# A change to a kernel

A Trainium2 kernel in raw Bass. Each change is traced through the code before it is run; then its result is given, and at the end why.

## The inputs

From the reference program:

~~~python
kernel_name = 'mk_prb_d1_jaxref_r4_1e84d6'
_drawn_inputs = setup_inputs
def setup_inputs(seed: int=0):
    np.random.seed(seed)
    _w = jnp.asarray
    def _L0_attn_setup():
        import jax, jax.numpy as jnp
        import numpy as np
        N_HEADS = 16
        HEAD_DIM = 64
        ROPE_THETA = 10000.0
        EPS = 1e-06
        def _rmsnorm(x, w):
            rms = jnp.sqrt(jnp.mean(jnp.square(x), axis=-1, keepdims=True) + EPS)
            return x / rms * w
        def _rope(x, cos, sin):
            x1, x2 = jnp.split(x, 2, axis=-1)
            return jnp.concatenate([x1 * cos - x2 * sin, x1 * sin + x2 * cos], axis=-1)
        key = jax.random.key(seed)
        ks = jax.random.split(key, 3)
        B, T, C = (2, 512, 256)
        x = jax.random.normal(ks[0], (B, T, C), dtype=jnp.float32)
        wqkv = jax.random.normal(ks[1], (3 * N_HEADS * HEAD_DIM, C), dtype=jnp.float32) * C ** (-0.5)
        wo = jax.random.normal(ks[2], (C, N_HEADS * HEAD_DIM), dtype=jnp.float32) * (N_HEADS * HEAD_DIM) ** (-0.5)
        q_norm_w = jnp.ones((HEAD_DIM,), dtype=jnp.float32)
        k_norm_w = jnp.ones((HEAD_DIM,), dtype=jnp.float32)
        return {'x': x, 'wqkv': wqkv, 'wo': wo, 'q_norm_w': q_norm_w, 'k_norm_w': k_norm_w}
    _L0_attn_in = _L0_attn_setup()
    def _L0_ffn_setup():
        import jax, jax.numpy as jnp
        import numpy as np
        B, S, H, E = (2, 2048, 256, 8)
        SCALE = 0.5
        key = jax.random.key(seed)
        k1, k2 = jax.random.split(key)
        x = jax.random.normal(k1, (B, S, H), dtype=jnp.float32)
        gate_w = jax.random.normal(k2, (E, H), dtype=jnp.float32) * 0.02
        coeff = SCALE * (1.0 + 0.05 * jnp.arange(E, dtype=jnp.float32))
        expert_w = coeff[:, None, None] * jnp.eye(H, dtype=jnp.float32)
        return {'x': x, 'gate_w': gate_w, 'expert_w': expert_w}
    _L0_ffn_in = _L0_ffn_setup()
    _d = {'L0_attn_x': _L0_attn_in['x'], 'L0_attn_wqkv': _L0_attn_in['wqkv'], 'L0_attn_wo': _L0_attn_in['wo'], 'L0_attn_q_norm_w': _L0_attn_in['q_norm_w'], 'L0_attn_k_norm_w': _L0_attn_in['k_norm_w'], 'L0_ffn_gate_w': _L0_ffn_in['gate_w'], 'L0_ffn_expert_w': _L0_ffn_in['expert_w']}
    _x0 = _d['L0_attn_x']
    _d['L0_attn_x'] = jax.random.normal(jax.random.fold_in(jax.random.key(seed), 1), (16, 512, 256), dtype=_x0.dtype)
    del _x0
    return _d
def setup_inputs(seed=0):
    import zlib
    import numpy as np
    out = dict(_drawn_inputs(seed))
    spreads = {'L0_attn_q_norm_w': (1.0, 0.6), 'L0_attn_k_norm_w': (1.0, 0.6)}
    factors = {}
    for name, (base, spread) in spreads.items():
        noise = np.random.default_rng([zlib.crc32(name.encode()), seed]).standard_normal(out[name].shape)
        drawn = base * np.exp(spread * noise) if base else spread * noise
        out[name] = jnp.asarray(drawn.astype(out[name].dtype))
    for name, factor in factors.items():
        out[name] = (out[name] * factor).astype(out[name].dtype)
    return out
~~~

## The kernel

This version passes the check below. Parts that the changes do not touch are left out, as marked.

~~~python
from contextlib import ExitStack
from functools import lru_cache
import numpy as np
import concourse.bass as bass
from concourse import mybir
from concourse.alu_op_type import AluOpType as ALU
ACT = mybir.ActivationFunctionType
AX = mybir.AxisListType
F32 = mybir.dt.float32
F32R = mybir.dt.float32r
BF16 = mybir.dt.bfloat16
U32 = mybir.dt.uint32
I32 = mybir.dt.int32
P = 128
HEADS = 16
D = 64
HEADS_OF_PAIR = 2
PAIRS = HEADS // HEADS_OF_PAIR
SCALE = D ** -0.5
# ... lines 20 to 22 left out
TERMS = ((0, 0), (0, 1), (1, 0))
ITEMS = (1, 3, 2, 0)
BANKS = 4
GROUP = 2
DEPTH = 3
# ... lines 28 to 34 stand in the diff
    def __init__(self, eng):
        self.eng, self.n = eng, {}
    def __call__(self, sem, by=1):
        self.n[sem] = self.n.get(sem, 0) + by
        return self.n[sem]
def block_program(nc, x, wqkv_t, wo_t, norm_w, rope_cos, rope_sin, expert_t, out):
    B, T, C = x.shape
    NT = T // P
    NC = C // P
    E = expert_t.shape[2]
    PW = 2 * D
    U = B * PAIRS
    G = B // GROUP
    GT = GROUP * NT
    NS = GT + E - 1
    assert PW == P and E == PAIRS and C == 2 * P and T == 512 and B % GROUP == 0 and GROUP == 2
    x_rows = x.rearrange("b (t p) c -> b p t c", p=P)
    out_rows = out.rearrange("b (t p) c -> b p t c", p=P)
    with ExitStack() as ctx:
        def sb(name, shape, dt=F32):
            return ctx.enter_context(nc.sbuf_tensor(name, shape, dt))
        def sem(name):
            return ctx.enter_context(nc.semaphore(name))
# ... lines 58 to 62 left out
        ident = sb("ident", [P, P])
        ident_b = sb("ident_b", [P, P], BF16)
        mask_b = sb("mask_b", [P, P], BF16)
        ident_x = sb("ident_x", [P, P], BF16)
        mask_x = sb("mask_x", [P, P], BF16)
# ... lines 68 to 72 left out
        before = sb("before", [P, E, E])
# ... lines 74 to 90 left out
        earlier = sb("earlier", [P, E, E])
# ... lines 92 to 112 left out
        q_t = sb("q_t", [P, 2, T], F32R)
        k_t = sb("k_t", [P, 2, T], F32R)
        prob = sb("prob", [P, 2, sum(range(1, NT + 1)) * P])
        prob_t = sb("prob_t", [P, 2, NT, T])
        neg_max = sb("neg_max", [P, NT, 2])
        row_sum = sb("row_sum", [P, 2, NT, 2])
        sum_inv = sb("sum_inv", [P, NT, 2])
# ... lines 120 to 123 left out
        ps_s = [ctx.enter_context(nc.psum_tensor(f"ps_s{i}", [P, 2, 512], F32)) for i in range(2)]
        ps_g = [ctx.enter_context(nc.psum_tensor(f"ps_g{i}", [P, 512], F32)) for i in range(BANKS)]
# ... lines 126 to 134 left out
        s_w_free = sem("s_w_free")
# ... lines 136 to 147 left out
        s_products = sem("s_products")
        s_rot = sem("s_rot")
        s_scaled = sem("s_scaled")
# ... lines 151 to 164 stand in the diff
        s_onehot = sem("s_onehot")
        s_rank = sem("s_rank")
        s_rank_taken = sem("s_rank_taken")
# ... lines 168 to 187 left out
        s_y_last = [sem(f"s_y_last{i}") for i in range(GROUP)]
# ... lines 189 to 194 left out
        def live(u):
            return 0 <= u < U
        def pair_of(u):
            return u % PAIRS
        def batch_of(u):
            return u // PAIRS
        def gate_cols(u):
            return E if pair_of(u) == 0 else 0
        def tile(t):
            return slice(t * P, (t + 1) * P)
        def width(k):
            return (ITEMS[k] + 1) * P
        def turns_x(u):
            return pair_of(u) == XT_PAIR and 0 <= batch_of(u) and batch_of(u) + 1 < B
        def ranks_in(u):
            return batch_of(u) // GROUP if live(u) and u % (GROUP * PAIRS) == PAIRS - 1 else None
# ... lines 211 to 213 left out
        def sorted_tiles(u):
            found = []
            for g in range(G):
                for s in range(NS):
# ... lines 218 to 233 stand in the diff
            if not 3 <= u < U + 3:
                return None
            return divmod(u - 3, 2)
        def prob_at(k):
            return sum(width(n) for n in range(k))
        def narrow(k):
            return ITEMS[k] <= 1
# ... lines 241 to 276 stand in the diff
            return NC if u < -1 else uses_until(u - 1) + len(uses(u - 1))
# ... lines 278 to 286 stand in the diff
            return (slice(0, 2), slice(2, NT)) if b == B - 1 else (slice(0, NT),)
        def scatters(u):
            for n in range(3):
                g = slots_in(u - 1 - n)
                if g is not None and g < G - 1:
                    return g, range(3 * n, min(3 * n + 3, GT))
            for n in range(2):
                g = slots_in(u - n)
                if g == G - 1:
                    return g, range(NT * n, NT * n + NT)
            return None
        def gathers(u):
            found = []
            for n in range(2):
                b = back_in(u - n)
                if b is not None and b < B - GROUP:
                    found.append((b, range(2 * n, 2 * n + 2)))
                elif b is not None and n == 0:
                    found.append((b, range(NT)))
# ... lines 306 to 310 left out
        def loads(i, of=2):
# ... lines 312 to 314 left out
        def weight_chunks():
            stop = (0, E + 3 * PW, E + PAIRS * 3 * PW // 2, E + PAIRS * 3 * PW)
            places = ((0, 0), (0, stop[1]), (0, 2 * stop[1]), (0, stop[1] + stop[2]), (1, 0), (2, 0))
            for n, (to, at) in enumerate(places):
                c, first, last = n % NC, stop[n // NC], stop[n // NC + 1]
# ... lines 320 to 323 left out
        def _(sp):
            sp.dma_start(xin[:, :, :], x_rows[0]).then_inc(s_x_first, 16)
            for n, (dst, src, raw) in enumerate(weight_chunks()):
                if n == 2:
                    for dst, table in ((nw[:, :, :], norm_w), (t_cos[:, :, 0, :], rope_cos), (t_sin[:, :, 0, :], rope_sin)):
                        sp.dma_start(dst, table).then_inc(s_consts_pool, 16)
# ... lines 330 to 356 left out
            def unit(u):
# ... lines 358 to 374 left out
                if b is not None:
                    for n, rows in enumerate(row_parts(b)):
                        sp.wait_ge(s_y_added, b + 1 + n)
                        sp.dma_start(out_rows[b][:, rows, :], acc[:, b % 4, rows, :]).then_inc(s_out_stored[b % 2], 16)
# ... lines 379 to 383 left out
        def _(pool):
# ... lines 385 to 410 left out
            pool.affine_select(out=mask_x[:, D:P], in_=mask_x[:, D:P], compare_op=ALU.is_ge, fill=MASKED,
                               base=0, pattern=[[-1, D]], channel_multiplier=1).then_inc(s_pool_self, 1)
# ... lines 413 to 423 left out
            def rotate(u, t):
                cos, sin, rot = [y.rearrange("p (h two d) -> p h two d", two=2, d=D // 2)
                                 for y in (qk_cos[:, t % 2, :], qk_sin[:, t % 2, :], qk_rot[:, t, :])]
                pool.wait_ge(s_products, NT * u + t + 1)
                for a in range(2):
                    r = pool.tensor_tensor(rot[:, :, a, :], cos[:, :, a, :], sin[:, :, 1 - a, :], ALU.add)
                r.then_inc(s_rot, 1)
            def scale(u, ts):
                pool.wait_ge(s_sums, NT * u + ts[-1] + 1)
                pool.tensor_tensor(rms_inv[:, ts[0]:ts[-1] + 1, :], ss[:, ts[0]:ts[-1] + 1, :], neg_half[:, :, :],
                                   ALU.pow).then_inc(s_pool_self, 1)
                pool.wait_ge(s_pool_self, seen(s_pool_self))
                for t in ts:
                    rot = qk_rot[:, t, :].rearrange("p (n d) -> p n d", d=D)
                    r = pool.tensor_tensor(rot, rot, rms_inv[:, t, :].unsqueeze(2).to_broadcast([P, 4, D]), ALU.mult)
                return r
# ... lines 440 to 446 left out
            def gather_rows(b, ts):
                g, half = divmod(b, GROUP)
                for n in range(2):
                    pool.wait_ge(s_y_stored[n], 16 * ((NS * (g + 1) + 1 - n) // 2))
                if 1 <= b < B - GROUP:
                    pool.wait_ge(s_y_added, b)
                for t in ts:
                    at = slot_i[:, g % 2, half * NT + t:half * NT + t + 1]
                    pool.indirect_dma_start(gathered(b)[:, t, :], None, y_dram[g % 2],
# ... lines 456 to 466 stand in the diff
                if live(u) and pair_of(u) == STATS_PAIR and batch_of(u) + 1 < B:
                    row_deviations(batch_of(u) + 1)
                if scatters(u):
# ... lines 470 to 475 stand in the diff
            for table in (t_cos, t_sin):
                r = pool.tensor_copy(table[:, :, 1, :], table[:, :, 0, :])
            r.then_inc(s_pool_self, 1)
            pool.wait_ge(s_pool_self, seen(s_pool_self))
            for table in (t_cos, t_sin):
                for t in range(NT):
                    r = pool.tensor_tensor(table[:, t, :, :], table[:, t, :, :], nw[:, :, :], ALU.mult)
# ... lines 483 to 486 left out
        def _(act):
            def take_xt(b):
                for c in range(NC):
                    act.wait_ge(s_xt, NC * b + c + 1)
                    act.activation(xn_t[:, 0, c, :], ps_g[xt_bank(b, c)][:, :], ACT.Copy).then_inc(s_xt_hi, 1)
            def take_qkv(u, t):
                gate = gate_cols(u)
                ps = ps_g[qkv_bank(u, t)][:, gate:]
                n = NT * u + t
                act.wait_ge(s_qkv, n + 1)
                if n >= 2:
                    act.wait_ge(s_sums, n - 1)
# ... lines 499 to 534 stand in the diff
                act.wait_ge(s_we_loaded[n % 2], loads(n))
                if n >= 2:
                    act.wait_ge(s_we_stored[n % 2], loads(n - 2))
                act.activation(w_tile[:, n % 2, 0, :, :], we_raw[:, n % 2, :, :], ACT.Copy).then_inc(s_split_hi, 1)
            def take_o(u):
                act.wait_ge(s_o, u + 1)
                act.activation(o_t[:, 0, u % 4, :], ps_g[g_bank(u + 1, "o")][:, :], ACT.Copy).then_inc(s_o_hi, 1)
            def take_xs(u, i):
                act.wait_ge(s_xs_t, i + 1)
                act.activation(x_cols_s[:, i % DEPTH, 0, :, :].rearrange("p c t -> p (c t)"), ps_g[g_bank(u, f"xs{i}")][:, 0:C],
                               ACT.Copy).then_inc(s_xs_hi, 1)
            def take_ys(u, i):
                act.wait_ge(s_expert, i + 1)
                if i >= 2:
# ... lines 549 to 599 stand in the diff
                act.activation(dst[:, 0, :], raw, ACT.Copy).then_inc(s_w_hi, 1)
            high_weights(0)
            high_weights(1)
            take_xt(0)
# ... lines 604 to 606 left out
        def _(pe):
            until = [() for _ in range(BANKS)]
            def bank(i, *released):
                for sem, n in until[i]:
                    pe.wait_ge(sem, n)
                until[i] = released
                return ps_g[i]
            def product(ps, lhs, rhs, parts):
                for c in parts:
                    for a, b in TERMS:
                        r = pe.matmul(ps, lhs(a, c), rhs(b, c), start=(c == parts[0] and (a, b) == TERMS[0]),
                                      stop=(c == parts[-1] and (a, b) == TERMS[-1]))
                return r
            def transpose_xn(b):
                pe.wait_ge(s_xn_pe, b + 1)
                for c in range(NC):
                    ps = bank(xt_bank(b, c), (s_xt_lo, NC * b + c + 1))
                    for t in range(NT):
                        r = pe.transpose(ps[:, tile(t)], xn[:, b % GROUP, t, tile(c)], ident[:, :])
                    r.then_inc(s_xt, 1)
            def qkv(u, t):
                b, gate = batch_of(u), gate_cols(u)
                at = E - gate + pair_of(u) * 3 * PW
                if pair_of(u) == 0 and t == 0:
                    pe.wait_ge(s_xt_lo, NC * (b + 1))
                if u in (1, PAIRS // 2) and t == 0:
                    pe.wait_ge(s_w_free, 4 if u == 1 else 6)
                n = NT * u + t
                product(bank(qkv_bank(u, t), (s_products, n + 1))[:, 0:gate + 3 * PW], lambda a, c: xn_t[:, a, c, tile(t)],
                        lambda w, c: w_qkv[:, w, c, at:at + gate + 3 * PW], range(NC)).then_inc(s_qkv, 1)
            def transpose_xs(u, i):
                pe.wait_ge(s_xs_loaded[i % DEPTH], loads(i, DEPTH))
                ps = bank(g_bank(u, f"xs{i}"), (s_xs_lo, i + 1))
# ... lines 640 to 642 left out
            def expert(u, i):
                pe.wait_ge(s_xs_lo, i + 1)
                pe.wait_ge(s_w_tile[i % DEPTH], loads(i, DEPTH))
                product(bank(g_bank(u, f"ex{i}"), (s_ys, i + 1))[:, 0:C], lambda a, c: x_cols_s[:, i % DEPTH, a, c, :],
                        lambda w, c: w_tile[:, i % DEPTH, w, c, :], range(NC)).then_inc(s_expert, 1)
            def ranks(u):
                g, n = ranks_in(u), (GT + 1) * E
                pe.wait_ge(s_onehot, GROUP * (g + 1))
                ps = bank(g_bank(u, "rank"), (s_rank_taken, g + 1))
                pe.matmul(ps[:, 0:n], tri_b[:, :], onehot_b[:, :], start=True, stop=False, skip_group_check=True)
                for back in range(1, GT + 1):
                    r = pe.matmul(ps[:, back * E:n], ones_b[:, :], onehot_b[:, 0:n - back * E], start=False,
                                  stop=(back == GT), skip_group_check=True)
                r.then_inc(s_rank, 1)
            def project(u):
                group, half = projection(u)
                pe.wait_ge(s_o_lo, 2 * group + 2)
                pe.wait_ge(s_wo_split, pair_of(2 * group) + 2)
                ps = bank(g_bank(u, "proj"), (s_proj_added, u - 2))
                for t in (2 * half, 2 * half + 1):
                    r = product(ps[:, (t % 2) * C:(t % 2 + 1) * C], lambda a, n: o_t[:, a, (2 * group + n) % 4, tile(t)],
                                lambda w, n: w_out[:, w, pair_of(2 * group + n), :], range(2))
                r.then_inc(s_proj, 1)
            def transpose_qk(u):
                pe.wait_ge(s_scaled, u + 1)
                for n in range(2):
                    ps = bank(qk_bank(u, n), (s_qk_lo, 2 * u + n + 1))
# ... lines 670 to 708 stand in the diff
                        rows = slice(h * D, (h + 1) * D)
                        r = pe.matmul(ps[rows, j * P:], v[:, u % 3, j, rows], prob_t[:, h, j, j * P:],
# ... lines 711 to 755 stand in the diff
            for u in units:
                unit(u)
        @block.vector
        def _(dve):
# ... lines 760 to 773 left out
            def normalise_x(b):
# ... lines 775 to 777 left out
                if b >= GROUP:
                    dve.wait_ge(s_scattered, 16 * GT * (b // GROUP))
# ... lines 780 to 783 left out
            def take_xt(b):
                for c in range(NC):
                    dve.wait_ge(s_xt_hi, NC * b + c + 1)
                    dve.tensor_tensor(xn_t[:, 1, c, :], ps_g[xt_bank(b, c)][:, :],
                                      xn_t[:, 0, c, :].bitcast(F32), ALU.subtract).then_inc(s_xt_lo, 1)
            def start_rows(b):
                if b >= 4:
                    dve.wait_ge(s_out_stored[b % 2], loads(b - 4))
                dve.tensor_tensor(acc[:, b % 4, :, :], xin[:, :, :], xn[:, b % GROUP, :, :], ALU.add).then_inc(s_x_free, 1)
            def choose(b):
# ... lines 794 to 801 left out
                at = b % GROUP * NT
# ... lines 803 to 832 left out
            def take_xs(u, i):
                dve.wait_ge(s_xs_hi, i + 1)
                dve.tensor_tensor(x_cols_s[:, i % DEPTH, 1, :, :].rearrange("p c t -> p (c t)"),
                                  ps_g[g_bank(u, f"xs{i}")][:, 0:C],
                                  x_cols_s[:, i % DEPTH, 0, :, :].rearrange("p c t -> p (c t)").bitcast(F32), ALU.subtract)\
                    .then_inc(s_xs_lo, 1)
            def add_experts(b, rows):
                dve.wait_ge(*back_sem(b))
                dve.wait_ge(s_proj_added, PAIRS * b + (PAIRS if rows.stop == NT else PAIRS - 1))
# ... lines 842 to 849 left out
            def rope_products(u, t):
# ... lines 851 to 854 left out
                src = ps_g[qkv_bank(u, t)][:, gate:gate + 2 * PW].rearrange("p (n h d) -> p n h d", n=2, h=2)
                for dst, table in ((qk_cos, t_cos), (qk_sin, t_sin)):
                    r = dve.tensor_tensor(dst[:, t % 2, :].rearrange("p (n h d) -> p n h d", n=2, h=2), src,
                                          table[:, t, :, :].unsqueeze(2).to_broadcast([P, 2, 2, D]), ALU.mult)
                r.then_inc(s_products, 1)
                dve.tensor_reduce(ss[:, t, :], qk_sq[:, t % 2, :, :], AX.X, ALU.add).then_inc(s_sums, 1)
            def take_qk(u):
                for n, dst in enumerate((k_t, q_t)):
                    dve.wait_ge(s_qk_hi, 2 * u + n + 1)
# ... lines 864 to 883 stand in the diff
                    .then_inc(s_o_lo, 1)
            def take_projection(u):
                group, half = projection(u)
                b, i = batch_of(2 * group), g_bank(u, "proj")
                rows = slice(2 * half, 2 * half + 2)
                dve.wait_ge(s_proj, u - 2)
                if u >= 5:
                    dve.wait_ge(s_proj_added, u - 4)
# ... lines 892 to 908 stand in the diff
                    row_stats(batch_of(u) + 1)
                if slots_in(u) == G - 1:
                    find_slots(slots_in(u))
# ... lines 912 to 914 left out
                if live(u) and pair_of(u) == START_PAIR:
                    start_rows(batch_of(u))
                if live(u + 1) and pair_of(u) == CHOOSE_PAIR and u > 0:
                    choose(batch_of(u) + 1)
                if slots_in(u) is not None and slots_in(u) < G - 1:
                    find_slots(slots_in(u))
                if slots_in(u - 1) is not None and slots_in(u - 1) < G - 1:
# ... lines 922 to 952 stand in the diff
                    split_weights(u)
            def low_weights(n):
                dst, src, raw = tuple(weight_chunks())[n]
                dve.wait_ge(s_w_hi, n + 1)
                dve.tensor_tensor(dst[:, 1, :], raw, dst[:, 0, :].bitcast(F32), ALU.subtract)\
                    .then_inc(s_w_free, 1)
# ... lines 959 to 961 left out
            low_weights(0)
            low_weights(1)
            take_xt(0)
            dve.wait_ge(s_iota_dve, 1)
            own(dve.tensor_scalar(thresholds[:, :], tile_no[:, 0:GT], float(P), None, ALU.mult))
# ... lines 967 to 969 left out
def rope_tables(T, half):
# ... lines 971 to 975 left out
def kernel(**inputs):
# ... lines 977 to 979 left out
    B, T, C = x.shape
# ... lines 981 to 1004 left out
~~~

## The check

Each version is built for the chip and then run in the instruction-level simulator with its race detector on. The run must end, and the outputs must be finite and agree with the reference within bounds. A version can fail by a data race, a semaphore race, a deadlock, NaN or inf, wrong values, a read of memory that it has not written, or a refusal by the build. The simulator fills memory that was never written with NaN and refuses most reads of bytes that still belong to an earlier tile. The race detector takes semaphore waits and drains, with what follows from them, as order. Queue order serves between TensorE's matmuls and transposes, except in the row-tile case below; on another engine it does not order a compute instruction's write after an earlier compute instruction's read, whatever the distance. It also counts as data races, when nothing orders them, two engines on one PSUM bank and 32-partition quadrant, reads included; two matmuls from different row tiles of one tiling mode into one bank and quadrant; and two Pool instructions in which different Q7 cores both read or both write the same 16 partitions, the cores being counted from each operand's start partition. A wait on an engine's compute instruction covers its earlier compute instructions. Most reads of SBUF or PSUM bytes last written under another tensor's name are refused, padding included.

## Change 1, to the kernel above

~~~diff
--- before.py
+++ after.py
@@ -28,7 +28,7 @@
 LAST = (1, 1, 1, 2, 2, 2, 3, 3, 3, 4, 4, 4, 5, 5, 5)
 STATS_PAIR = 4
 NORM_PAIR = 5
-XT_PAIR = 6
+XT_PAIR = 5
 START_PAIR = 1
 CHOOSE_PAIR = 7
 class Seen:
@@ -151,14 +151,13 @@
         s_qk_t = sem("s_qk_t")
         s_qk_hi = sem("s_qk_hi")
         s_qk_lo = sem("s_qk_lo")
-        s_scores = sem("s_scores")
-        s_max = sem("s_max")
-        s_prob = sem("s_prob")
-        s_pt = sem("s_pt")
-        s_prob_t = sem("s_prob_t")
-        s_inv = sem("s_inv")
-        s_narrow = sem("s_narrow")
-        s_wide = sem("s_wide")
+        s_scores = [sem(f"s_scores{k}") for k in range(NT)]
+        s_max = [sem(f"s_max{k}") for k in range(NT)]
+        s_prob = [sem(f"s_prob{k}") for k in range(NT)]
+        s_inv = [sem(f"s_inv{n}") for n in range(2)]
+        s_scaled_prob = [sem(f"s_scaled_prob{k}") for k in range(NT)]
+        s_pt = [sem(f"s_pt{k}") for k in range(NT)]
+        s_prob_t = [sem(f"s_prob_t{k}") for k in range(NT)]
         s_o = sem("s_o")
         s_o_hi = sem("s_o_hi")
         s_o_lo = sem("s_o_lo")
@@ -218,16 +217,20 @@
                     if u == (U - 6 + LAST[s] if g == G - 1 else min(U - 6, g * GROUP * PAIRS + 13 + s)):
                         found.append(g * NS + s)
             return tuple(found)
+        def tiles_now(u):
+            return sorted_tiles(u) if u >= U - 6 else ()
+        def tiles_before(u):
+            return sorted_tiles(u - 1) if u - 1 < U - 6 else ()
         def back_in(u):
             for b in range(B):
                 g, half = divmod(b, GROUP)
-                if u == (U + half if g == G - 1 else g * GROUP * PAIRS + 28 + 3 * half):
+                if u == (U + half if g == G - 1 else g * GROUP * PAIRS + (29 if g < G - 2 else 28) + 3 * half):
                     return b
             return None
         def added_in(u):
             for b in range(B):
                 g, half = divmod(b, GROUP)
-                if u == (U + 1 + half if g == G - 1 else min(U, g * GROUP * PAIRS + 30 + 3 * half)):
+                if u == (U + 1 + half if g == G - 1 else min(U, g * GROUP * PAIRS + (31 if g < G - 2 else 30) + 3 * half)):
                     return b
             return None
         def projection(u):
@@ -241,36 +244,41 @@
         def pt_parts(k):
             return ((0, 2),) if narrow(k) else ((0, 1), (1, 2))
         def pt_count(u, k, part):
-            return sum(len(pt_parts(n)) for n in range(NT)) * u + sum(len(pt_parts(n)) for n in range(k)) + part + 1
+            return len(pt_parts(k)) * u + part + 1
         @lru_cache(None)
         def uses(u):
             found = []
-            tiles = sorted_tiles(u)
+            now = tiles_now(u)
+            if live(u):
+                found += ["s"]
+            found += [f"ex{i}" for i in tiles_before(u)]
             if live(u - 1):
-                found += ["pt2.0", "pt2.1", "pt3.0"]
-            found += [f"xs{i}" for i in tiles[0:2]]
-            if live(u + 1):
-                found += ["qkv3"]
+                found += ["pt3.0"]
+            found += [f"xs{i}" for i in sorted_tiles(u)[0:2]]
+            if live(u + 2):
+                found += ["qkv0"]
             if live(u - 1):
                 found += ["o"]
-            found += [f"ex{i}" for i in tiles[0:1]] + [f"xs{i}" for i in tiles[2:3]]
-            found += [f"ex{i}" for i in tiles[1:3]]
-            if turns_x(u):
-                found += ["xt0", "xt1"]
+            found += [f"ex{i}" for i in now[0:1]] + [f"xs{i}" for i in now[2:3]]
+            if live(u + 2):
+                found += ["qkv1"]
+            if live(u):
+                found += ["pt1.0"]
             if projection(u):
                 found += ["proj"]
+            found += [f"ex{i}" for i in now[1:3]]
+            if live(u):
+                found += ["pt0.0", "pt1.1"]
             if live(u + 1):
                 found += ["kt", "qt"]
             if live(u + 2):
-                found += ["qkv0"]
-            if live(u):
-                found += ["pt0.0"]
-            if live(u + 2):
-                found += ["qkv1", "qkv2"]
+                found += ["qkv2", "qkv3"]
+            if turns_x(u):
+                found += ["xt0", "xt1"]
             if ranks_in(u) is not None:
                 found += ["rank"]
             if live(u):
-                found += ["pt1.0", "pt1.1"]
+                found += ["pt2.0", "pt2.1"]
             return tuple(found)
         @lru_cache(None)
         def uses_until(u):
@@ -278,9 +286,16 @@
         def g_bank(u, use):
             return (uses_until(u) + uses(u).index(use)) % BANKS
         def qkv_bank(u, t):
-            return g_bank(u - 1 if t >= 3 else u - 2, f"qkv{t}")
+            return g_bank(u - 2, f"qkv{t}")
         def qk_bank(u, n):
             return g_bank(u - 1, ("kt", "qt")[n])
+        def pt_bank(u, k, part):
+            return g_bank(u + 1 if k == 3 else u, f"pt{k}.{part}")
+        def score_ps(u, k):
+            if k == 0:
+                return ps_g[g_bank(u, "s")][:, :].rearrange("p (h w) -> p h w", h=HEADS_OF_PAIR)
+            at = 3 * P if k == 3 else 0
+            return ps_s[k // 2][:, :, at:at + width(k)]
         def xt_bank(b, c):
             return g_bank((b - 1) * PAIRS + XT_PAIR, f"xt{c}") if b else c
         def row_parts(b):
@@ -456,11 +471,6 @@
                                             bass.IndirectOffsetOnAxis(ap=at, axis=0)).then_inc(back_sem(b)[0], 16)
             def unit(u):
                 if live(u + 1):
-                    if u >= 0:
-                        pool.wait_ge(s_qk_t, 2 * (u + 1))
-                    rotate(u + 1, 0)
-                    rotate(u + 1, 1)
-                    scale(u + 1, (0, 1))
                     rotate(u + 1, 2)
                     rotate(u + 1, 3)
                     scale(u + 1, (2, 3)).then_inc(s_scaled, 1)
@@ -470,6 +480,12 @@
                     scatter_rows(*scatters(u))
                 for b, ts in gathers(u):
                     gather_rows(b, ts)
+                if live(u + 2):
+                    if live(u + 1):
+                        pool.wait_ge(s_qk_t, 2 * (u + 2))
+                    rotate(u + 2, 0)
+                    rotate(u + 2, 1)
+                    scale(u + 2, (0, 1))
             row_deviations(0)
             pool.wait_ge(s_consts_pool, 48)
             pool.tensor_scalar(nw[:, 0, :], nw[:, 0, :], SCALE * D, None, ALU.mult)
@@ -499,36 +515,39 @@
                 act.activation(qk_sq[:, t % 2, :, 0:D], ps[:, 0:2 * PW].rearrange("p (n d) -> p n d", d=D), ACT.Square)
                 if gate:
                     act.activation(scores_g[:, t, :], ps_g[qkv_bank(u, t)][:, 0:E], ACT.Copy).then_inc(s_gate, 1)
+                if u >= 3:
+                    act.wait_ge(s_o, u - 2)
                 act.activation(v[:, u % 3, t, :], ps[:, 2 * PW:3 * PW], ACT.Copy).then_inc(s_v, 1)
-            def take_qk(u):
-                for n, dst in enumerate((k_t, q_t)):
-                    act.wait_ge(s_qk_t, 2 * u + n + 1)
-                    act.activation(dst[:, 0, :], ps_g[qk_bank(u, n)][:, :], ACT.Copy).then_inc(s_qk_hi, 1)
+            def take_qk(u, n):
+                act.wait_ge(s_qk_t, 2 * u + n + 1)
+                act.activation((k_t, q_t)[n][:, 0, :], ps_g[qk_bank(u, n)][:, :], ACT.Copy).then_inc(s_qk_hi, 1)
             def softmax(u, k):
-                i, w, n = ITEMS[k], width(k), NT * u + k
-                act.wait_ge(s_max, n + 1)
-                if n == 0:
+                w = width(k)
+                act.wait_ge(s_max[k], u + 1)
+                if k >= 2:
+                    act.wait_ge(s_max[5 - k], u + 1)
+                if k == 3 and u >= 1:
+                    act.wait_ge(s_pt[3], pt_count(u - 1, 3, 0))
+                if u == 0 and k == 0:
                     act.wait_ge(s_w_free, 6)
                 for h in range(HEADS_OF_PAIR):
-                    r = act.activation(prob[:, h, prob_at(k):prob_at(k) + w], ps_s[n % 2][:, h, 0:w], ACT.Exp, bias=neg_max[:, i, h:h + 1],
-                                       scale=1.0, accum_out=row_sum[:, u % 2, k, h:h + 1])
-                    r.then_inc(s_prob, 1)
-            def take_pt(u, k):
+                    r = act.activation(prob[:, h, prob_at(k):prob_at(k) + w], score_ps(u, k)[:, h, :], ACT.Exp,
+                                       bias=neg_max[:, ITEMS[k], h:h + 1], scale=1.0, accum_out=row_sum[:, u % 2, k, h:h + 1])
+                r.then_inc(s_prob[k], 1)
+            def take_pt(u, k, part):
                 i, w = ITEMS[k], width(k)
-                if u == 0 and k == 0:
-                    act.wait_ge(s_w_free, 4)
-                for part, (h0, h1) in enumerate(pt_parts(k)):
-                    act.wait_ge(s_pt, pt_count(u, k, part))
-                    act.activation(prob_t[:, h0:h1, 0:i + 1, tile(i)],
-                                   ps_g[g_bank(u + k // 2, f"pt{k}.{part}")][:, 0:(h1 - h0) * w].rearrange("p (h j q) -> p h j q",
-                                                                                                 h=h1 - h0, q=P),
-                                   ACT.Copy).then_inc(s_prob_t, 1)
+                h0, h1 = pt_parts(k)[part]
+                act.wait_ge(s_pt[k], pt_count(u, k, part))
+                act.activation(prob_t[:, h0:h1, 0:i + 1, tile(i)],
+                               ps_g[pt_bank(u, k, part)][:, 0:(h1 - h0) * w].rearrange("p (h j q) -> p h j q", h=h1 - h0, q=P),
+                               ACT.Copy).then_inc(s_prob_t[k], 1)
             def scale_probs(u, k):
-                n, w = NT * u + k, width(k)
-                act.wait_ge(s_inv, 2 * u + k // 2 + 1)
+                w = width(k)
+                act.wait_ge(s_inv[k // 2], u + 1)
                 for h in range(HEADS_OF_PAIR):
-                    r = act.activation(prob[:, h, prob_at(k):prob_at(k) + w], prob[:, h, prob_at(k):prob_at(k) + w], ACT.Copy, scale=sum_inv[:, k, h:h + 1])
-                r.then_inc(s_narrow, 1)
+                    r = act.activation(prob[:, h, prob_at(k):prob_at(k) + w], prob[:, h, prob_at(k):prob_at(k) + w], ACT.Copy,
+                                       scale=sum_inv[:, k, h:h + 1])
+                r.then_inc(s_scaled_prob[k], 1)
             def split_weights(n):
                 act.wait_ge(s_wo_loaded, 16)
                 act.activation(w_out[:, 0, n, :], wo_raw[:, n, :], ACT.Copy)
@@ -549,51 +568,64 @@
                     act.wait_ge(s_y_stored[i % 2], loads(i - 2))
                 act.activation(y_rows_s[:, i % 2, :], ps_g[g_bank(u, f"ex{i}")][:, 0:C], ACT.Copy).then_inc(s_ys, 1)
             def unit(u):
-                tiles = sorted_tiles(u)
+                now = tiles_now(u)
                 if live(u - 1):
-                    take_pt(u - 1, 2)
-                    take_pt(u - 1, 3)
-                for i in tiles[0:2]:
+                    take_pt(u - 1, 2, 1)
+                    scale_probs(u - 1, 3)
+                if live(u):
+                    softmax(u, 0)
+                for i in tiles_before(u):
+                    take_ys(u, i)
+                if live(u - 1):
+                    take_pt(u - 1, 3, 0)
+                if live(u):
+                    softmax(u, 1)
+                for i in sorted_tiles(u)[0:2]:
                     take_xs(u, i)
-                if live(u + 1):
-                    take_qkv(u + 1, 3)
-                if live(u):
-                    softmax(u, 0)
-                    softmax(u, 1)
+                if live(u):
+                    softmax(u, 3)
+                if u == -1:
+                    high_weights(2)
+                    high_weights(3)
+                if live(u + 2):
+                    take_qkv(u + 2, 0)
                 if live(u - 1):
                     take_o(u - 1)
+                for i in now[0:1]:
+                    take_ys(u, i)
+                for i in now[2:3]:
+                    take_xs(u, i)
+                if live(u):
+                    scale_probs(u, 0)
+                if live(u + 2):
+                    take_qkv(u + 2, 1)
+                if live(u):
+                    if u == 0:
+                        act.wait_ge(s_w_free, 4)
+                    take_pt(u, 1, 0)
+                    softmax(u, 2)
+                for i in now[1:3]:
+                    take_ys(u, i)
+                if live(u):
+                    take_pt(u, 0, 0)
+                if live(u + 1):
+                    take_qk(u + 1, 0)
+                if live(u):
+                    take_pt(u, 1, 1)
+                if live(u + 1):
+                    take_qk(u + 1, 1)
                 if u == -1:
-                    for n in range(2, 6):
-                        high_weights(n)
-                for i in tiles[0:1]:
-                    take_ys(u, i)
-                for i in tiles[2:3]:
-                    take_xs(u, i)
-                if live(u):
-                    scale_probs(u, 0)
+                    high_weights(4)
+                    high_weights(5)
+                if live(u + 2):
+                    take_qkv(u + 2, 2)
+                    take_qkv(u + 2, 3)
                 if turns_x(u):
                     take_xt(batch_of(u) + 1)
-                for i in tiles[1:3]:
-                    take_ys(u, i)
                 if 0 <= u < E:
                     split_weights(u)
-                if live(u + 1):
-                    take_qk(u + 1)
-                if live(u):
-                    softmax(u, 2)
-                if live(u + 2):
-                    take_qkv(u + 2, 0)
-                if live(u):
-                    take_pt(u, 0)
-                if live(u + 2):
-                    take_qkv(u + 2, 1)
-                if live(u):
-                    softmax(u, 3)
-                if live(u + 2):
-                    take_qkv(u + 2, 2)
-                if live(u):
-                    scale_probs(u, 3)
-                    take_pt(u, 1)
+                if live(u):
+                    take_pt(u, 2, 0)
             def high_weights(n):
                 dst, src, raw = tuple(weight_chunks())[n]
                 act.wait_ge(w_loaded[n], 16)
@@ -670,39 +702,60 @@
                     for t in range(NT):
                         r = pe.transpose(ps[:, tile(t)], qk_rot[:, t, tile(1 - n)], ident[:, :])
                     r.then_inc(s_qk_t, 1)
-            def scores(u, k0):
-                n0 = NT * u + k0
-                if k0 == 0:
-                    pe.wait_ge(s_qk_lo, 2 * (u + 1))
-                if n0 >= 2:
-                    pe.wait_ge(s_prob, 2 * n0)
+            def scores(u):
+                pe.wait_ge(s_qk_lo, 2 * (u + 1))
+                if u >= 1:
+                    for k in range(NT):
+                        pe.wait_ge(s_prob[k], u)
+                bank(g_bank(u, "s"), (s_prob[0], u + 1))
+                def mask(h, k, half, first):
+                    ident_h, mask_h = (ident_b, mask_b) if h == half else (ident_x, mask_x)
+                    rows, at = slice(h * D, (h + 1) * D), ITEMS[k] * P
+                    pe.matmul(score_ps(u, k)[:, h, at + half * D:at + P], ident_h[rows, :], mask_h[rows, half * D:P],
+                              start=first, stop=False, skip_group_check=True)
+                def term(h, k, m, first, last):
+                    (a, b), rows = TERMS[m], slice(h * D, (h + 1) * D)
+                    return pe.matmul(score_ps(u, k)[:, h, first:last], q_t[rows, a, tile(ITEMS[k])], k_t[rows, b, first:last],
+                                     start=False, stop=(m == 2), skip_group_check=True)
                 for half in range(2):
-                    for n in (n0, n0 + 1):
-                        at = ITEMS[n - NT * u] * P
+                    mask(0, 0, half, half == 0)
+                    mask(1, 1, half, half == 0)
+                for half in range(2):
+                    mask(0, 1, half, half == 0)
+                    mask(1, 2, half, half == 0)
+                for half in range(2):
+                    mask(0, 2, half, half == 0)
+                    mask(1, 3, half, False)
+                for half in range(2):
+                    mask(0, 3, half, False)
+                    mask(1, 0, half, False)
+                for m in range(3):
+                    term(0, 1, m, 0, 2 * P)
+                    term(1, 0, m, 0, 2 * P)
+                for m in range(3):
+                    term(0, 1, m, 2 * P, 4 * P)
+                    term(1, 1, m, 0, 2 * P)
+                for m in range(3):
+                    last = term(0, 0, m, 0, 2 * P), term(1, 1, m, 2 * P, 4 * P)
+                for k, r in enumerate(last):
+                    r.then_inc(s_scores[k], 1)
+                for k in (2, 3):
+                    for m in range(3):
                         for h in range(HEADS_OF_PAIR):
-                            ident_h, mask_h = (ident_b, mask_b) if h == half else (ident_x, mask_x)
-                            rows = slice(h * D, (h + 1) * D)
-                            pe.matmul(ps_s[n % 2][:, h, at + half * D:at + P], ident_h[rows, :], mask_h[rows, half * D:P],
-                                      start=(half == 0), stop=False, skip_group_check=True)
-                for n in (n0, n0 + 1):
-                    i, w = ITEMS[n - NT * u], width(n - NT * u)
-                    for m, (a, b) in enumerate(TERMS):
-                        for h in range(HEADS_OF_PAIR):
-                            rows = slice(h * D, (h + 1) * D)
-                            r = pe.matmul(ps_s[n % 2][:, h, 0:w], q_t[rows, a, tile(i)], k_t[rows, b, 0:w],
-                                          start=False, stop=(m == 2), skip_group_check=True)
-                    r.then_inc(s_scores, 1)
-            def transpose_probs(u, k):
-                n = NT * u + k
-                pe.wait_ge(s_narrow if narrow(k) else s_wide, 2 * u + k // 2 + 1)
-                for part, (h0, h1) in enumerate(pt_parts(k)):
-                    ps = bank(g_bank(u + k // 2, f"pt{k}.{part}"), (s_prob_t, pt_count(u, k, part)))
-                    for h in range(h0, h1):
-                        for j in range(ITEMS[k] + 1):
-                            r = pe.transpose(ps[:, tile((h - h0) * (ITEMS[k] + 1) + j)], prob[:, h, prob_at(k) + j * P:prob_at(k) + (j + 1) * P], ident[:, :])
-                    r.then_inc(s_pt, 1)
+                            r = term(h, k, m, 0, width(k))
+                    r.then_inc(s_scores[k], 1)
+            def transpose_probs(u, k, part):
+                h0, h1 = pt_parts(k)[part]
+                pe.wait_ge(s_scaled_prob[k], u + 1)
+                ps = bank(pt_bank(u, k, part), (s_prob_t[k], pt_count(u, k, part)))
+                for h in range(h0, h1):
+                    for j in range(ITEMS[k] + 1):
+                        r = pe.transpose(ps[:, tile((h - h0) * (ITEMS[k] + 1) + j)],
+                                         prob[:, h, prob_at(k) + j * P:prob_at(k) + (j + 1) * P], ident[:, :])
+                r.then_inc(s_pt[k], 1)
             def values(u):
-                pe.wait_ge(s_prob_t, pt_count(u, NT - 1, 0))
+                for k in range(NT):
+                    pe.wait_ge(s_prob_t[k], pt_count(u, k, len(pt_parts(k)) - 1))
                 ps = bank(g_bank(u + 1, "o"), (s_o_lo, u + 1))
                 for j in range(NT):
                     for h in range(HEADS_OF_PAIR):
@@ -711,45 +764,46 @@
                                       start=(j == 0), stop=(j == NT - 1), skip_group_check=True)
                 r.then_inc(s_o, 1)
             def unit(u):
-                tiles = sorted_tiles(u)
-                if live(u):
-                    scores(u, 0)
+                now = tiles_now(u)
+                if live(u):
+                    scores(u)
+                for i in tiles_before(u):
+                    expert(u, i)
                 if live(u - 1):
-                    transpose_probs(u - 1, 2)
-                    transpose_probs(u - 1, 3)
-                for i in tiles[0:2]:
+                    transpose_probs(u - 1, 3, 0)
+                for i in sorted_tiles(u)[0:2]:
                     transpose_xs(u, i)
-                if live(u + 1):
-                    qkv(u + 1, 3)
+                if live(u + 2):
+                    qkv(u + 2, 0)
                 if live(u - 1):
                     values(u - 1)
-                for i in tiles[0:1]:
+                for i in now[0:1]:
                     expert(u, i)
-                for i in tiles[2:3]:
+                for i in now[2:3]:
                     transpose_xs(u, i)
-                if projection(u) and not tiles and not turns_x(u):
+                if live(u + 2):
+                    qkv(u + 2, 1)
+                if live(u):
+                    transpose_probs(u, 1, 0)
+                if projection(u):
                     project(u)
-                if live(u):
-                    scores(u, 2)
-                for i in tiles[1:3]:
+                for i in now[1:3]:
                     expert(u, i)
-                if turns_x(u):
-                    transpose_xn(batch_of(u) + 1)
-                if projection(u) and (tiles or turns_x(u)):
-                    project(u)
+                if live(u):
+                    transpose_probs(u, 0, 0)
+                    transpose_probs(u, 1, 1)
                 if live(u + 1):
                     transpose_qk(u + 1)
                 if live(u + 2):
-                    qkv(u + 2, 0)
-                if live(u):
-                    transpose_probs(u, 0)
-                if live(u + 2):
-                    qkv(u + 2, 1)
                     qkv(u + 2, 2)
+                    qkv(u + 2, 3)
+                if turns_x(u):
+                    transpose_xn(batch_of(u) + 1)
                 if ranks_in(u) is not None:
                     ranks(u)
                 if live(u):
-                    transpose_probs(u, 1)
+                    transpose_probs(u, 2, 0)
+                    transpose_probs(u, 2, 1)
             pe.wait_ge(s_masks_pe, 1)
             transpose_xn(0)
             pe.wait_ge(s_w_free, 2)
@@ -864,20 +918,22 @@
                     dve.tensor_tensor(dst[:, 1, :], ps_g[qk_bank(u, n)][:, :], dst[:, 0, :].bitcast(F32), ALU.subtract)\
                         .then_inc(s_qk_lo, 1)
             def row_max(u, k):
-                i, w = ITEMS[k], width(k)
-                dve.wait_ge(s_scores, NT * u + k + 1)
-                dve.tensor_reduce(neg_max[:, i, :], ps_s[(NT * u + k) % 2][:, :, 0:w], AX.X, ALU.max, negate=True).then_inc(s_max, 1)
-            def scale_probs(u, k0):
-                dve.wait_ge(s_prob, 2 * (NT * u + k0 + 2))
-                dve.reciprocal(sum_inv[:, k0:k0 + 2, :], row_sum[:, u % 2, k0:k0 + 2, :]).then_inc(s_inv, 1)
-                dve.wait_ge(s_inv, 2 * u + k0 // 2 + 1)
-                for k in (k0, k0 + 1):
+                dve.wait_ge(s_scores[k], u + 1)
+                if k >= 2:
+                    dve.wait_ge(s_scores[5 - k], u + 1)
+                dve.tensor_reduce(neg_max[:, ITEMS[k], :], score_ps(u, k), AX.X, ALU.max, negate=True).then_inc(s_max[k], 1)
+            def scale_probs(u, n):
+                for k in (2 * n, 2 * n + 1):
+                    dve.wait_ge(s_prob[k], u + 1)
+                dve.reciprocal(sum_inv[:, 2 * n:2 * n + 2, :], row_sum[:, u % 2, 2 * n:2 * n + 2, :]).then_inc(s_inv[n], 1)
+                dve.wait_ge(s_inv[n], u + 1)
+                for k in (2 * n, 2 * n + 1):
                     if not narrow(k):
-                        n, w = NT * u + k, width(k)
+                        w = width(k)
                         for h in range(HEADS_OF_PAIR):
-                            r = dve.tensor_scalar(prob[:, h, prob_at(k):prob_at(k) + w], prob[:, h, prob_at(k):prob_at(k) + w], sum_inv[:, k, h:h + 1], None,
-                                                  ALU.mult)
-                        r.then_inc(s_wide, 1)
+                            r = dve.tensor_scalar(prob[:, h, prob_at(k):prob_at(k) + w], prob[:, h, prob_at(k):prob_at(k) + w],
+                                                  sum_inv[:, k, h:h + 1], None, ALU.mult)
+                        r.then_inc(s_scaled_prob[k], 1)
             def take_o(u):
                 dve.wait_ge(s_o_hi, u + 1)
                 dve.tensor_tensor(o_t[:, 1, u % 4, :], ps_g[g_bank(u + 1, "o")][:, :], o_t[:, 0, u % 4, :].bitcast(F32), ALU.subtract)\
@@ -892,17 +948,17 @@
                 dve.tensor_tensor(acc[:, b % 4, rows, :], ps_g[i][:, :].rearrange("p (t c) -> p t c", c=C),
                                   acc[:, b % 4, rows, :], ALU.add).then_inc(s_proj_added, 1)
             def unit(u):
-                tiles = sorted_tiles(u)
+                now = tiles_now(u)
+                if live(u + 1):
+                    rope_products(u + 1, 3)
                 if live(u):
                     row_max(u, 0)
                     row_max(u, 1)
-                for i in tiles[0:2]:
-                    take_xs(u, i)
-                if live(u + 1):
-                    rope_products(u + 1, 3)
+                    row_max(u, 3)
+                    row_max(u, 2)
                 if u == -1:
-                    for n in range(2, 6):
-                        low_weights(n)
+                    low_weights(2)
+                    low_weights(3)
                 if live(u) and batch_of(u) + 1 < B and pair_of(u) == NORM_PAIR:
                     normalise_x(batch_of(u) + 1)
                 if live(u) and batch_of(u) + 1 < B and pair_of(u) == STATS_PAIR:
@@ -922,31 +978,33 @@
                     find_tiles(slots_in(u - 1))
                 if live(u):
                     scale_probs(u, 0)
-                for i in tiles[2:3]:
+                for i in sorted_tiles(u)[0:2]:
                     take_xs(u, i)
+                if live(u + 2):
+                    rope_products(u + 2, 0)
                 if live(u - 1):
                     take_o(u - 1)
-                if live(u):
-                    row_max(u, 2)
-                if turns_x(u):
-                    take_xt(batch_of(u) + 1)
+                for i in now[2:3]:
+                    take_xs(u, i)
+                if live(u + 2):
+                    rope_products(u + 2, 1)
                 if projection(u):
                     take_projection(u)
                 b = added_in(u)
                 if b is not None:
                     for rows in row_parts(b):
                         add_experts(b, rows)
+                if live(u):
+                    scale_probs(u, 1)
                 if live(u + 1):
                     take_qk(u + 1)
-                if live(u):
-                    row_max(u, 3)
-                if live(u + 2):
-                    rope_products(u + 2, 0)
-                    rope_products(u + 2, 1)
-                if live(u):
-                    scale_probs(u, 2)
+                if u == -1:
+                    low_weights(4)
+                    low_weights(5)
                 if live(u + 2):
                     rope_products(u + 2, 2)
+                if turns_x(u):
+                    take_xt(batch_of(u) + 1)
                 if ranks_in(u) is not None:
                     take_rank(u)
                 if 0 <= u < E:
~~~

### Trace

1. Hunks in order.
 - `XT_PAIR` goes 6→5.
 - Scalar softmax semaphores become lists, per item except `s_inv`, which has one per pair of items, and `s_narrow`/`s_wide` become `s_scaled_prob[k]`.
 - `tiles_now`/`tiles_before` are added; `back_in`/`added_in` move by one for g < G-2.
 - `uses` is reordered and gains "s". `score_ps` puts item 0 of both heads in one `ps_g` bank and items 2 and 3 in `ps_s[1]`.
 - Pool: rotations 0 and 1 move to the unit two ahead.
 - ACT: `softmax`, `take_pt`, `scale_probs` are rekeyed, the unit is reordered, and v gains a wait on `s_o`.
 - PE: `scores` is rewritten for all four items; the unit is reordered.
 - DVE: `row_max`, `scale_probs` are rekeyed and the unit is reordered.

2. Geometry. `ITEMS=(1,3,2,0)` gives widths 256, 512, 384, 128. Item 1 is `ps_s[0][:, h, 0:512]`, one bank per head. Item 2 is columns 0:384 and item 3 is 384:512 of `ps_s[1]`, bank h. Item 0 is 2×256 columns of a single `ps_g` bank, call it S. Everything fits its bank.

3. Does the rotation match the issue order? The steady unit has s, pt3.0, qkv0, o, qkv1, pt1.0, proj, pt0.0, pt1.1, kt, qt, qkv2, qkv3, pt2.0, pt2.1. PE issues exactly that. Predecessors four back: s←qkv2, pt3.0←qkv3(u+1), freed by `rope_products(u+1, 3)` at the head of the DVE unit; qkv0←pt2.0, o←pt2.1, freed by `take_pt(u - 1, 2, 1)` at the head of the ACT unit; qkv1←s (`s_prob[0]`), qt←proj, pt2.1←qt. No cycle. At u=-2, `uses_until` is NC=2 and qkv0..3 take banks 2,3,0,1.

4. Late units. With three tiles: s, pt3, xs0, xs1, qkv0, o, ex0, xs2, qkv1. ex0 follows xs0, freed by DVE `take_xs` after `scale_probs(u, 0)`, which needs only softmax 0 and 1. At u=122, `tiles_before` gives tile 121's expert and `tiles_now` the two new ones. Nothing is counted twice.

5. Is `prob` overwritten early? PE issues the transposes of items 0, 1, 2 of u-1 before `scores(u)`, so `s_max` covers them. Item 3 is transposed after `scores(u)`, closed by `act.wait_ge(s_pt[3], pt_count(u - 1, 3, 0))`. `sum_inv[3]` is rewritten after `s_prob[3]` of u, behind ACT's `scale_probs(u - 1, 3)`.

6. Two engines on `ps_s[1]`: `row_max` for 2 and 3 waits on both `s_scores`, and `softmax` for k≥2 waits on both `s_max`. The refill waits on all four `s_prob`. Those close.

7. v: slot (u+2)%3 equals (u-1)%3. `act.wait_ge(s_o, u - 2)`, called with u+2, asks for u, which `values(u - 1)` supplies. Its inputs, `s_prob_t[2]` and `s_prob_t[3]`, come from ACT instructions ahead of the wait. No deadlock.

8. xn_t: at pair 5, `qkv(u+2, 0..3)` is pair 7, issued before `transpose_xn`; pair 6 starts the next batch. DVE `normalise_x` at pair 5 precedes `take_xt`. Fine.

9. Pool: `rotate(u+2, 0)` waits `s_qk_t` ≥ 2(u+2), raised by `transpose_qk(u + 1)`, whose `s_scaled` Pool raised earlier in the same unit. `rotate(u+1, 2)` is covered by the wait one unit before.

10. Startup weights: PE `qkv(1, 0)` needs `s_w_free` 4; ACT and DVE handle chunks 2 and 3 before it is needed. Chunks 4 and 5 come after `take_qk(0)`; `softmax` waits for 6. The raw placement lines are left out.

11. Gathers: for g=0, tile s=14 enters at unit 27, its expert at 28, the gather at 29, the add at 31. For g=6 the last tile runs at 122 and the gather starts at 124.

12. Values in S. `mask(0, 0, half, half == 0)` starts the bank and clears all its bits; `mask(1, 0, half, False)` comes later and finds them clear. The arithmetic is right if the order holds. Is it held? Head 0 takes `rows` 0:64 and head 1 takes 64:128, both K=64 and M=128, so they are two row tiles of one tiling mode. Both write all four quadrants of S.

13. Sequence on S: mask(0,0)×2 on row tile 0; five other mask pairs or half-pairs; mask(1,0)×2 on row tile 64; `term(1, 0, m, 0, 2 * P)` three times on row tile 64; the second loop, touching only `ps_s[0]`; then `term(0, 0, m, 0, 2 * P)` on row tile 0. No semaphore wait and no full-array matmul stands between them: the only waits are at the head of `scores`. The removed code used `ps_s[n % 2][:, h, ...]`, one bank per row tile, so this access is new.

14. Might alternation save it? Each tile's stream is serial and the Trainium skill's tensor engine page says matmuls start and end in program order, so the spacing likely avoids actual overlap. But its PSUM page says different row tiles may not use one bank at the same time and software must synchronise them, and the check states queue order serves except across row tiles. Under that rule the pair mask(0,0), mask(1,0) is unordered, at u=0 already. Whether the detector credits the spacing through the same-tile neighbours is the remaining doubt.

15. Weighing. Bank rotation, probabilities, v, xn_t and gathers close on printed lines. The one place left is S, shared by two row tiles with nothing but queue order between them, met in the first `scores`. It does not depend on the schedule. The forecast is a data race reported in that bank; a pass remains possible if the detector accepts the interleaving as order.

Verdict before the run: it fails with a data race (chance of passing: 42 in 100).

### Result

The version failed with a data race.

~~~text
PsumBankConflict: PSUM bank conflict (core 0): PE WRITE(ps_g0) and the earlier PE WRITE(ps_g0) both use PSUM bank 4, partitions 0-31, and nothing orders them: the earlier instruction is PE instruction #67 and engine PE is only synchronized with PE instructions through #52. PSUM collision: two Tensor Engine matmuls from different row tiles (stationary operands at SBUF partitions 0 and 64, tiling mode 64x128) write the same PSUM bank quadrant (partitions 0-127 and 0-127) without ordering. The PE array runs different row tiles of one tiling mode concurrently; on trn2 this is NRT error 1004 (PSUM_COLLISION) at 4 or more fp32 columns per matmul and silently wrong sums at 1-2 columns.
Prior Instruction I-14841 :  PE Matmult out=[dt.float32@ps_g0_set+192:[[512, 128], [1, 64]]] in=[dt.bfloat16@mask_x_set+64:[[128, 64], [1, 64]], dt.bfloat16@ident_x_set:[[128, 64], [1, 128]]] start_tensor_calc=False stop_tensor_calc=False tile_size=(64, 128) tile_position=(0, 0) 
Current Instruction I-14852 :  PE Matmult out=[dt.float32@ps_g0_set+384:[[512, 128], [1, 128]]] in=[dt.bfloat16@mask_x_set+8192:[[128, 64], [1, 128]], dt.bfloat16@ident_x_set+8192:[[128, 64], [1, 128]]] start_tensor_calc=False stop_tensor_calc=False tile_size=(64, 128) tile_position=(64, 0) 
~~~

## Trying a fix

Steps 12 to 14 found this. The message's earlier write, `ps_g0` column 192, is `mask(0, 0, 1, False)` at SBUF partition 0; its current write, column 384, is `mask(1, 0, 0, False)` at partition 64. A repair must order both handovers of S, including `term(1, 0, ...)` to `term(0, 0, ...)`.

~~~diff
--- before.py
+++ after.py
@@ -153,4 +153,5 @@
         s_qk_lo = sem("s_qk_lo")
         s_scores = [sem(f"s_scores{k}") for k in range(NT)]
+        s_row_tile = sem("s_row_tile")
         s_max = [sem(f"s_max{k}") for k in range(NT)]
         s_prob = [sem(f"s_prob{k}") for k in range(NT)]
@@ -712,6 +713,6 @@
                     ident_h, mask_h = (ident_b, mask_b) if h == half else (ident_x, mask_x)
                     rows, at = slice(h * D, (h + 1) * D), ITEMS[k] * P
-                    pe.matmul(score_ps(u, k)[:, h, at + half * D:at + P], ident_h[rows, :], mask_h[rows, half * D:P],
-                              start=first, stop=False, skip_group_check=True)
+                    return pe.matmul(score_ps(u, k)[:, h, at + half * D:at + P], ident_h[rows, :], mask_h[rows, half * D:P],
+                                     start=first, stop=False, skip_group_check=True)
                 def term(h, k, m, first, last):
                     (a, b), rows = TERMS[m], slice(h * D, (h + 1) * D)
@@ -719,6 +720,7 @@
                                      start=False, stop=(m == 2), skip_group_check=True)
                 for half in range(2):
-                    mask(0, 0, half, half == 0)
+                    r = mask(0, 0, half, half == 0)
                     mask(1, 1, half, half == 0)
+                r.then_inc(s_row_tile, 1)
                 for half in range(2):
                     mask(0, 1, half, half == 0)
@@ -727,4 +729,5 @@
                     mask(0, 2, half, half == 0)
                     mask(1, 3, half, False)
+                pe.wait_ge(s_row_tile, 2 * u + 1)
                 for half in range(2):
                     mask(0, 3, half, False)
@@ -732,9 +735,12 @@
                 for m in range(3):
                     term(0, 1, m, 0, 2 * P)
-                    term(1, 0, m, 0, 2 * P)
+                    r = term(1, 0, m, 0, 2 * P)
+                r.then_inc(s_row_tile, 1)
                 for m in range(3):
                     term(0, 1, m, 2 * P, 4 * P)
                     term(1, 1, m, 0, 2 * P)
                 for m in range(3):
+                    if m == 0:
+                        pe.wait_ge(s_row_tile, 2 * u + 2)
                     last = term(0, 0, m, 0, 2 * P), term(1, 1, m, 2 * P, 4 * P)
                 for k, r in enumerate(last):
~~~

Each unit adds two increments of `s_row_tile`, each waited for before the other row tile enters S, at 2u+1 and 2u+2. Both increments come from matmuls already issued, so no wait can deadlock, and the second follows the first wait. The bits and values stay as they were. The new risks are one more semaphore against the 256 on the core, of which some are reserved, and a later fault in the reordered units that this race hid. The other score banks keep one row tile each. Chance of passing: 76 in 100.

The patched version passed the check.

The run confirms that the two waits on `s_row_tile` leave no race that the check finds; it does not test either wait alone, and the patched version was not run on a chip. The patch cures the fault and keeps both heads of item 0 in S. The waits order the row tiles' writes to S; other matmuls issued before a wait, which write other banks, may still be in flight after it. The first wait also holds `mask(0, 3, 0, False)`, which does not touch S.

## Why change 1 failed

The deciding rule is in the check, the message and the Trainium skill's PSUM page: software must synchronise different row tiles of one tiling mode that write one PSUM bank and quadrant. Before the change each head, and so each row tile, had a bank of its own. Increments attached to matmuls fire on completion. A chip's error needs real overlap, and matmuls start and end in program order, so harm at this spacing is unclear (not run).

The trace in hindsight. Steps 12 to 14 decided it, with the right pair and cause. Step 3, "freed by `take_pt(u - 1, 2, 1)`", is false for pt2.0: `take_pt(u, 2, 0)`, last in the preceding ACT unit, frees it; the quoted call frees pt2.1 only. Step 4, "tile 121's expert", is false: tiles run 0 to 119, and the one entering at unit 121 is 6 × 15 + 12 = 102. Step 13, "five other mask pairs or half-pairs", is false: they are six, half of (1,1), then (0,1), (1,2), (0,2), (1,3), then half of (0,3), ten matmuls. The failing result settles step 14's doubt: the detector gives no credit for spacing. Step 10 leaned on left-out placement lines.

To carry over. When a change lets matmuls from different row tiles of one tiling mode write one PSUM bank and quadrant, look for a semaphore wait, or other order that the check accepts, between the writes at each switch of row tile in that bank; queue order and intervening matmuls like those here do not count.
